# A change to a kernel

A Trainium2 kernel in raw Bass. Each change is traced through the code before it is run; then its result is given, and at the end why.

## The inputs

The reference program's inputs, by name, type and shape:

~~~text
x: float32 [16, 56, 512]
ctx_4096: float32 [16, 1500, 512]
L0_xattn_Wq: float32 [512, 512]
L0_xattn_bq: float32 [512]
L0_xattn_Wk: float32 [512, 512]
L0_xattn_bk: float32 [512]
L0_ffn_gate_w: float32 [16, 512]
L0_ffn_bias: float32 [16]
L0_ffn_Wg: float32 [16, 256, 512]
L0_ffn_Wu: float32 [16, 256, 512]
L0_ffn_Wd: float32 [16, 512, 256]
L0_ffn_Sg: float32 [256, 512]
L0_ffn_Su: float32 [256, 512]
L0_ffn_Sd: float32 [512, 256]
~~~

## The kernel

This version passes the check below. Parts that the changes do not touch are left out, as marked.

~~~python
import concourse.bass as bass
from concourse import mybir
from contextlib import ExitStack
import numpy as np
BATCH, TEXT, DIM = 16, 56, 512
CTX = 1500
EXPERTS, INNER, TOPK = 16, 256, 4
P = 128
KD = DIM // P
KI = INNER // P
PAIRS = BATCH // 2
HALF = P // 2
PAIR_TOKENS = 2 * TEXT
TOKENS = BATCH * TEXT
ROW_TILE = 125
ROW_TILES = CTX // ROW_TILE
SHIFT = P - ROW_TILE
GROUPS = 3
PER_GROUP = ROW_TILES // GROUPS
CHUNKS = 3
CHUNK = CTX // CHUNKS
SCALE = float(DIM) ** -0.5
EPS = 1e-5
REGION = 1024
TILES_MAX = -(-TOKENS // P)
DUMP = EXPERTS * REGION
WFREE = KD * 2 * INNER + KI * DIM
UP = KD * 2 * INNER
ROW = DIM + EXPERTS
SETS = 3
THIRDS = 3
# ... lines 32 to 40 stand in the diff
C_STEP = C_DUMP + TOPK
C_TOK = C_STEP + 1
C_THR = C_TOK + 1
C_ALL = C_THR + TILES_MAX
class Chain:
    def __init__(self, eng, sem):
        self.eng, self.sem, self.base, self.n = eng, sem, 0, 0
    def mark(self, ins):
        ins.then_inc(self.sem, 1)
        self.n += 1
    def link(self, ins):
        self.mark(ins)
        self.eng.wait_ge(self.sem, self.base + self.n)
    def body(self, start, i, per):
        self.base, self.n = start + i * per, 0
    def now(self):
        return self.base + self.n
def moe_attention_kernel(nc, x, ctx, ctx_t, wq, bq, wk, bk, gate_t, gate_b, experts, shared,
# ... lines 59 to 61 left out
    i32, u32 = mybir.dt.int32, mybir.dt.uint32
    ALU, ACT, AX = mybir.AluOpType, mybir.ActivationFunctionType, mybir.AxisListType
# ... lines 64 to 68 left out
    with es:
        def sb(name, shape, dt=fp32):
            return es.enter_context(nc.sbuf_tensor(name, shape, dt))
        def sem(name):
            return es.enter_context(nc.semaphore(name))
        def before(name, shape, later):
            with nc.sbuf_tensor(name, shape, fp32) as first:
                pass
            left = int(np.prod(shape[1:]))
            seconds = []
# ... lines 79 to 86 stand in the diff
            with nc.sbuf_tensor("ctx_cols", [P, KD * 2 * CTX], fp32) as ctx_cols:
                with nc.sbuf_tensor("w_qk", [P, 2 * KD * DIM], fp32) as w_qk:
                    pass
                with nc.sbuf_tensor("w_qk_rest", [P, 2 * KD * DIM - WFREE], fp32):
                    with nc.sbuf_tensor("shared_hi", [P, WFREE], f32r) as shared_hi:
# ... lines 92 to 95 left out
        sb("w_rest", [P, GROUPS * 2 * PER_GROUP * DIM + 2 * KD * CTX + 2 * KD * DIM - 3 * SETS * WFREE])
# ... lines 97 to 100 left out
        with nc.sbuf_tensor("shared_raw", [P, WFREE], fp32) as shared_raw:
# ... lines 102 to 118 left out
        zt_hi, zt_lo = (v[:, :].rearrange("p (k n) -> p k n", k=KI) for v in (zt_hi_cols, zt_lo_cols))
        probs_t, (y_sb,) = before("probs_t", [P, ROW_TILES * P], (("y_sb", 2 * DIM, fp32),))
# ... lines 121 to 163 left out
        token = sb("token", [P, PAIRS])
        token_over = sb("token_over", [P, PAIRS, TILES_MAX])
        token_parts = sb("token_parts", [P, PAIRS, 2])
        lists = sb("lists", [P, LISTS, 2])
# ... lines 168 to 177 stand in the diff
        above = sb("above", [P, EXPERTS, TILES_MAX])
        n_tiles = sb("n_tiles", [P, EXPERTS])
        active = sb("active", [P, EXPERTS])
        tiles_upto = sb("tiles_upto", [P, EXPERTS])
# ... lines 182 to 189 left out
        is_turn = sb("is_turn", [P, EXPERTS])
        is_turn_e = sb("is_turn_e", [P, EXPERTS])
        first_t = sb("first_t", [P, 1])
# ... lines 193 to 198 stand in the diff
        share_t = sb("share_t", [P, THIRDS])
        ready_t = sb("ready_t", [P, THIRDS])
        thirds_t = sb("thirds_t", [P, 1])
        all_thirds = sb("all_thirds", [P, 1])
        all_turns = sb("all_turns", [P, 1])
        last_turn = sb("last_turn", [P, 1])
        is_first = sb("is_first", [P, 1])
        odd_t = sb("odd_t", [P, 1])
        halves = sb("halves", [P, TILES // 2])
        half_at = sb("half_at", [P, TILES // 2])
        none16 = sb("none16", [P, EXPERTS])
        tables = sb("tables", [P, TABLES])
        plan = sb("plan", [1, TABLES * TILES], i32)
        take_at = [sb(f"take_at{i}", [P, 1], i32) for i in range(2)]
        add_at = [sb(f"add_at{i}", [P, 1], i32) for i in range(2)]
        taken = [sb(f"taken{i}", [P, ROW]) for i in range(2)]
        taken_w = sb("taken_w", [P, 2])
        taken_hi = sb("taken_hi", [P, KD, P], f32r)
        taken_lo = sb("taken_lo", [P, KD, P], f32r)
        ident = cst[:, C_ID:C_ID + P]
        iota16 = cst[:, C_IOTA:C_IOTA + EXPERTS]
        valid = cst[:, C_VALID:C_VALID + 1]
        scores = es.enter_context(nc.psum_tensor("scores", [P, CHUNKS, 512], fp32))
        b3, b4, b5, b6, b7 = (es.enter_context(nc.psum_tensor(n, [P, 512], fp32))
                              for n in ("b3", "b4", "b5", "b6", "b7"))
        x0_loaded, x_loaded, pad_loaded, c_loaded = sem("x0_loaded"), sem("x_loaded"), sem("pad_loaded"), sem("c_loaded")
        w_loaded, b_loaded, sh_loaded = [sem(f"w_loaded{k}") for k in range(KD)], sem("b_loaded"), sem("sh_loaded")
        shared_loaded = sem("shared_loaded")
        cols_loaded = [sem(f"cols_loaded{k}") for k in range(KD)]
        rows_loaded = [sem(f"rows_loaded{g}") for g in range(GROUPS)]
        cols_used, rows_used = sem("cols_used"), sem("rows_used")
        init_ready, init_stored = sem("init_ready"), sem("init_stored")
        var_ready, rstd_ready, xn_ready = sem("var_ready"), sem("rstd_ready"), sem("xn_ready")
        xt_ready, xnt_ready = sem("xt_ready"), sem("xnt_ready")
        fold_ready, folded, g_ready, gt_ready = (sem("fold_ready"), sem("folded"), sem("g_ready"),
                                                         sem("gt_ready"))
        scores_ready, bias_ready, probs_ready = sem("scores_ready"), sem("bias_ready"), sem("probs_ready")
        pt_ready, ptt_ready, attended_ready = sem("pt_ready"), sem("ptt_ready"), sem("attended_ready")
        x1_ready, h_ready, ht_ready, htt_ready = sem("x1_ready"), sem("h_ready"), sem("ht_ready"), sem("htt_ready")
        gate_ready, gexp_ready, mask_ready = (sem("gate_ready"), sem("gexp_ready"), sem("mask_ready"))
# ... lines 239 to 246 stand in the diff
        take_named, add_named = sem("take_named"), sem("add_named")
        tt_ready, taken_hi_ready, taken_lo_ready, w_ready = (sem(n) for n in ("tt_ready", "taken_hi_ready",
                                                                              "taken_lo_ready", "w_ready"))
        gu_ready, half_ready, gated_ready, z_rows_ready = (sem(n) for n in ("gu_ready", "half_ready", "gated_ready",
                                                                           "z_rows_ready"))
        zt_ready, zt_hi_ready, zt_lo_ready = sem("zt_ready"), sem("zt_hi_ready"), sem("zt_lo_ready")
        yt_ready, ysb_ready = sem("yt_ready"), sem("ysb_ready")
        folded_half = sem("folded_half")
        waited = sem("waited")
        dve_step, pool_step = sem("dve_step"), sem("pool_step")
        block = es.enter_context(nc.Block())
        def settle(eng):
            eng.sem_inc(waited, 1)
        def pair_of(turn):
            return (turn + PAIRS - 1) % PAIRS
        def load_x(eng, turn):
            for b in range(2):
                at = pair_of(turn) if isinstance(turn, int) else turn - 1
# ... lines 265 to 267 left out
        def skip_of(turn):
            return SHIFT if isinstance(turn, int) and turn == 0 else 0
        def rows_in(turn):
            return ROW_TILE + skip_of(turn)
        fold_banks = (scores[:, 0, :], scores[:, 1, :], scores[:, 2, :], b6[:, :])
        probs_slots = probs[:, :].rearrange("p (n c q) -> p n c q", n=CHUNKS, q=P)
        probs_of_rows = probs_slots[:, :, :, SHIFT:]
        wq_sb = w_qk[:, 0:KD * DIM].rearrange("p (k n) -> p k n", k=KD)
        wk_sb = w_qk[:, KD * DIM:].rearrange("p (k n) -> p k n", k=KD)
        def entry(eng, table, at, most):
# ... lines 278 to 285 stand in the diff
                sp.dma_start(wq_sb[:, k, :], wq[:, k, :]).then_inc(w_loaded[k], 16)
                sp.dma_start(wk_sb[:, k, :], wk[:, k, :]).then_inc(w_loaded[k], 16)
            load_x(sp, 0)
            load_x(sp, 1)
            def load_cols(r, k):
                sp.dma_start(ctx_cols[:, k * 2 * CTX:(k + 1) * 2 * CTX],
                             ctx_t[bass.ds(r, 1), k, :, :].rearrange("a p n -> (a p) n")).then_inc(cols_loaded[k], 16)
            def load_rows(r, g, skip=0):
                for b in range(2):
                    rows = ctx_flat[bass.ds(r * (2 * CTX) + (b * CTX - skip * ROW_TILES), P * ROW_TILES), :]
# ... lines 296 to 305 left out
            sp.dma_start(h_rows[TOKENS:TOKENS + P, :], zero_rows[:]).then_inc(init_stored, 16)
# ... lines 307 to 319 left out
            def load_raw(k):
                e = entry(sp, T_LOAD, k, EXPERTS - 1)
                at = k % SETS * WFREE if isinstance(k, int) else sp.snap(k % SETS * WFREE, min_val=0,
                                                                        max_val=(SETS - 1) * WFREE)
                sp.dma_start(w_raw[:, bass.ds(at, WFREE)],
                             experts[bass.ds(e, 1), :, :].rearrange("a p n -> (a p) n")).then_inc(raw_loaded, 16)
                sp.wait_ge(raw_loaded, (k + 1) * 16)
                sp.sem_inc(raw_ready, THIRDS)
            for t in range(SHARED):
# ... lines 329 to 334 left out
                sp.dma_start(taken[t % 2][:, :], h_rows[t * P:(t + 1) * P, :]).then_inc(shared_taken[t % 2], 16)
            sp.wait_ge(plan_ready, 1)
# ... lines 337 to 341 left out
            n_turns = sp.value_load(plan[0:1, T_TURNS:T_TURNS + 1], min_val=TOPK, max_val=EXPERTS)
            with sp.Fori(SETS, n_turns) as k:
                sp.wait_ge(lo_ready, (k - (SETS - 1)) * THIRDS)
                settle(sp)
                load_raw(k)
        @block.gpsimd
        def _(pool):
# ... lines 349 to 354 stand in the diff
                               ).then_inc(added[i], 16)
            def power(i):
                pool.wait_ge(var_ready, i + 1)
                nc.gpsimd.tensor_tensor(rstd[:], var_eps[:], neg_half[:], ALU.pow).then_inc(rstd_ready, 1)
            power(0)
            power(1)
            with pool.Fori(1, PAIRS - 1) as p:
                power(p * 2)
# ... lines 363 to 368 stand in the diff
                    y_sb[:, t % 2 * DIM:(t % 2 + 1) * DIM], None, compute_op=ALU.add).then_inc(added[t % 2], 16)
            def gather(t, i):
                pool.wait_ge(take_named, t - (SHARED - 1))
                settle(pool)
                pool.wait_ge(tt_ready, t - 1)
                settle(pool)
                nc.gpsimd.indirect_dma_start(
                    taken[i][:, :], None, h_rows[:, :], bass.IndirectOffsetOnAxis(ap=take_at[i][:, 0:1], axis=0)
# ... lines 377 to 389 stand in the diff
                    None, compute_op=ALU.add).then_inc(added[i], 16)
            pool.wait_ge(shared_named, 1)
            power(2 * PAIRS - 1)
# ... lines 393 to 399 left out
            pool.wait_ge(plan_ready, 1)
            n_inner = inner_pairs(pool)
            gather(SHARED, 1)
            gather(SHARED + 1, 0)
            add_shared(4)
            gather(SHARED + 2, 1)
            gather(SHARED + 3, 0)
# ... lines 407 to 412 stand in the diff
                    gather(t + 5, k)
                    add(t, 1 - k)
            t = n_inner * 2 + (SHARED - 2)
            gather(t + 5, 0)
            for k in range(6):
                add(t + k, 1 - k % 2)
            for i in range(2):
                pool.wait_ge(added[i], n_inner * 16 + 48 + (SHARED + 1 - i) // 2 * 16)
        @block.tensor
        def _(pe):
            def transposes(bank, src):
                for k in range(KD):
                    last = nc.tensor.transpose(bank[:, k * P:(k + 1) * P], src[:, k * P:(k + 1) * P], ident)
                return last
            def x_transpose(p, bank):
                pe.wait_ge(xn_ready, p + 1)
                transposes(bank, xn).then_inc(xt_ready, 1)
            def fold():
                for k in range(KD):
                    pe.wait_ge(w_loaded[k], 32)
                    for m, bank in enumerate(fold_banks):
                        last = nc.tensor.matmul(bank, wq_sb[:, k, m * P:(m + 1) * P], wk_sb[:, k, :],
                                                start=(k == 0), stop=(k == KD - 1))
                        if k == KD - 1:
                            last.then_inc(fold_ready, 1)
                pe.wait_ge(b_loaded, 32)
                for m in range(KD):
                    for k in range(KD):
                        last = nc.tensor.matmul(b7[:, m:m + 1], wk_sb[:, k, m * P:(m + 1) * P], bq_sb[:, k:k + 1],
                                                start=(k == 0), stop=(k == KD - 1))
                for k in range(KD):
                    last = nc.tensor.matmul(b7[:, KD:KD + 1], bq_sb[:, k:k + 1].to_broadcast([P, P]),
                                            bk_sb[:, k:k + 1], start=(k == 0), stop=(k == KD - 1))
                last.then_inc(fold_ready, 1)
            def fold_c():
                for k in range(KD):
                    last = nc.tensor.matmul(b3[:, :], bk_sb[:, k:k + 1].to_broadcast([P, P]), wq_sb[:, k, :],
                                            start=(k == 0), stop=(k == KD - 1))
                last.then_inc(fold_ready, 1)
            def project(p):
                pe.wait_ge(xnt_ready, p + 1)
                for m in range(KD):
                    for k in range(KD):
                        last = nc.tensor.matmul(b7[:, m * P:(m + 1) * P], w_fold[:, k, m * P:(m + 1) * P],
                                                xn_t[:, k, :], start=(k == 0), stop=(k == KD - 1))
                last.then_inc(g_ready, 1)
            def score(p, k):
# ... lines 460 to 463 left out
                for n in range(CHUNKS):
                    for b in range(2):
                        at = (2 * k + b) * CTX + n * CHUNK
                        last = nc.tensor.matmul(scores[HALF * b:HALF * (b + 1), n, 0:CHUNK],
# ... lines 468 to 470 left out
                last.then_inc(cols_used, 1)
            def transpose_probs(p, g):
                bank = (b4, b5)[g % 2]
# ... lines 474 to 477 left out
                for c in range(PER_GROUP):
                    at, n = (g * PER_GROUP + c) * P + SHIFT - skip_of(p), rows_in(p)
                    last = nc.tensor.transpose(bank[0:n, c * P:(c + 1) * P], probs[:, at:at + n], ident)
                last.then_inc(pt_ready, 1)
            def attend(p, g):
                pe.wait_ge(ptt_ready, p * GROUPS + (g + 1))
                pe.wait_ge(rows_loaded[g], (p + 1) * 32)
                for c in range(PER_GROUP):
                    for b in range(2):
                        at = (g * PER_GROUP + c) * P + HALF * b
                        first, end = g + c == 0, g * PER_GROUP + c == ROW_TILES - 1
                        last = nc.tensor.matmul(b3[HALF * b:HALF * (b + 1), :],
# ... lines 490 to 492 left out
                last.then_inc(rows_used, 1)
            def h_transpose(r, bank):
                pe.wait_ge(h_ready, r + 1)
                transposes(bank, h).then_inc(ht_ready, 1)
            def gate(r, bank):
                pe.wait_ge(htt_ready, r + 1)
                for k in range(KD):
                    last = nc.tensor.matmul(bank[:, 0:EXPERTS], h_t_now[:, k, :], gate_sb[:, k, :],
                                            start=(k == 0), stop=(k == KD - 1))
                last.then_inc(gate_ready, 1)
# ... lines 503 to 507 left out
            def fill_lists(r):
                pe.wait_ge(spread_ready, r + 1)
                for e in range(EXPERTS):
                    at = 2 * EXPERTS + e * 2 * TILES_MAX
                    last = nc.tensor.matmul(scores[:, 0, at:at + 2 * TILES_MAX], spread[:, e, :],
                                            named[:, e, :, :].rearrange("p j c -> p (j c)"), start=True, stop=True)
                last.then_inc(lists_ready, 1)
            def lay_tables():
                pe.wait_ge(tables_ready, 1)
                for i in range(TABLES):
# ... lines 518 to 523 stand in the diff
            x_transpose(0, b5)
            pe.wait_ge(folded, 1)
            project(0)
            fold_c()
# ... lines 528 to 572 left out
            def taken_transpose(t, i):
                pe.wait_ge(gathered[i], (t - SHARED) // 2 * 16 + 16)
                settle(pe)
                transposes(b4, taken[i]).then_inc(tt_ready, 1)
            def shared_transpose(t):
                pe.wait_ge(shared_taken[t % 2], t // 2 * 16 + 16)
                transposes(b4, taken[t % 2]).then_inc(tt_ready, 1)
            def part(bank, a, w, at, k, n, start=False, stop=False):
                return nc.tensor.matmul(bank, a[:, k, :], w[:, bass.ds(at + k * n, n)], start=start, stop=stop)
# ... lines 582 to 587 left out
            def up_lo(t, i, hi, at):
                pe.wait_ge(taken_lo_ready, t + 1)
                settle(pe)
                for k in range(KD):
                    last = part(tile_banks[i][:, :], taken_lo, hi, at, k, 2 * INNER, stop=(k == KD - 1))
                last.then_inc(gu_ready, 1)
            def z_transpose(t):
                pe.wait_ge(z_rows_ready, t + 1)
                settle(pe)
                for i in range(KI):
                    last = nc.tensor.transpose(b5[:, i * P:(i + 1) * P], z_rows[:, i * P:(i + 1) * P], ident)
                last.then_inc(zt_ready, 1)
# ... lines 600 to 615 stand in the diff
                return turn, pe.snap(turn % SETS * WFREE, min_val=0, max_val=(SETS - 1) * WFREE)
            def split_turn(turn):
                pe.wait_ge(lo_ready, turn * THIRDS + THIRDS)
                settle(pe)
# ... lines 620 to 623 left out
            pe.wait_ge(shared_lo_ready, THIRDS)
# ... lines 625 to 650 left out
            lay_tables()
            down(3, 1, shared_hi, shared_lo, 0)
            up_hi(5, 1, shared_hi, shared_lo, 0)
            z_transpose(4)
# ... lines 655 to 661 stand in the diff
            down(5, 1, shared_hi, shared_lo, 0)
            pe.wait_ge(plan_ready, 1)
            n_inner = inner_pairs(pe)
            t = SHARED
            turn, at = turn_of(t)
            taken_transpose(t, 1)
            split_turn(turn)
            up_hi(t, 1, w_hi, w_lo, at)
            z_transpose(t - 1)
            up_lo(t, 1, w_hi, at)
# ... lines 672 to 674 left out
            split_turn(turn)
            up_hi(t + 1, 0, w_hi, w_lo, after)
            was, now = pe.alloc_register("pe_was"), pe.alloc_register("pe_now")
            pe.reg_mov(was, at)
# ... lines 679 to 684 stand in the diff
                    z_transpose(t - 1)
                    up_lo(t, k, w_hi, held(now))
                    turn, after = turn_of(t + 1)
                    taken_transpose(t + 1, 1 - k)
# ... lines 689 to 691 left out
                    pe.reg_mov(was, now)
                    pe.reg_mov(now, after)
# ... lines 694 to 700 left out
        def _(act):
            def copy_x_t(p, bank):
                act.wait_ge(xt_ready, p + 1)
                nc.scalar.copy(xn_t[:].rearrange("p k n -> p (k n)"), bank[:, :]).then_inc(xnt_ready, 1)
# ... lines 705 to 714 left out
            def copy_h_t(r, bank):
                act.wait_ge(ht_ready, r + 2)
                nc.scalar.copy(h_t_now[:].rearrange("p k n -> p (k n)"), bank[:, :]).then_inc(htt_ready, 1)
            def store_h(r):
                act.wait_ge(weights_ready, r + 1)
                settle(act)
                for b in range(2):
                    at = r * PAIR_TOKENS + b * TEXT
                    if not isinstance(r, int):
                        at = act.snap(at, min_val=0, max_val=TOKENS - TEXT)
                    act.dma_start(h_rows[bass.ds(at, TEXT), :],
                                  h[HALF * b:HALF * b + TEXT, :]).then_inc(h_stored, 16)
            def gate_exp(r, bank):
                act.wait_ge(gate_ready, r + 1)
                nc.scalar.activation(g_exp[:], bank[:, 0:EXPERTS], ACT.Exp, scale=-1.0).then_inc(gexp_ready, 1)
            def store_acc(first, n):
                act.wait_ge(x1_ready, first + n)
                at = pair_of(first)
# ... lines 733 to 741 left out
            act.dma_start(gate_bias[:], gate_b.to_broadcast([P, EXPERTS])).then_inc(sh_loaded, 16)
            act.sem_inc(h_stored, 16)
            for m in range(2):
                act.wait_ge(fold_ready, m + 1)
                nc.scalar.copy(w_fold[:, m, :], scores[:, m, :]).then_inc(folded_half, 1)
# ... lines 747 to 752 left out
            for n in range(THIRDS):
                nc.scalar.copy(shared_hi[:, n * THIRD:(n + 1) * THIRD], shared_raw[:, n * THIRD:(n + 1) * THIRD]
                               ).then_inc(shared_hi_ready, 1)
# ... lines 756 to 769 left out
            def third_hi(at):
                nc.scalar.copy(w_hi[:, bass.ds(at, THIRD)], w_raw[:, bass.ds(at, THIRD)]).then_inc(hi_ready, 1)
# ... lines 772 to 775 left out
            def taken_to_hi(t):
                act.wait_ge(tt_ready, t + 1)
                settle(act)
                nc.scalar.copy(taken_hi[:].rearrange("p k n -> p (k n)"), b4[:, :]).then_inc(taken_hi_ready, 1)
            def half(t, i):
                act.wait_ge(gu_ready, t + 1)
                settle(act)
                nc.scalar.activation(half_tanh[:], tile_banks[i][:, 0:INNER], ACT.Tanh, scale=0.5).then_inc(half_ready, 1)
            def z_to_hi(t):
                act.wait_ge(zt_ready, t + 1)
                settle(act)
                nc.scalar.copy(zt_hi_cols[:], b5[:, 0:INNER]).then_inc(zt_hi_ready, 1)
            def keep_y(t, i):
                act.wait_ge(yt_ready, t + 1)
# ... lines 790 to 799 stand in the diff
                upto = entry(act, T_PIECES, t - SHARED, THIRDS * EXPERTS)
                with act.If_lt(done, upto):
                    act.wait_ge(yt_ready, t - 1)
                    settle(act)
                    with act.Fori(act.snap(done, min_val=0, max_val=THIRDS * EXPERTS), upto) as n:
                        thirds_hi(n)
                    act.reg_mov(done, upto)
# ... lines 807 to 824 left out
            keep_y(1, 1)
            z_to_hi(3)
            half(4, 0)
            taken_to_hi(5)
            keep_y(2, 0)
# ... lines 830 to 835 stand in the diff
            third_hi(0)
            z_to_hi(5)
            third_hi(THIRD)
            half(6, 0)
            third_hi(2 * THIRD)
            keep_y(4, 0)
            act.wait_ge(plan_ready, 1)
            n_inner = inner_pairs(act)
            taken_to_hi(SHARED)
            def step(t, i):
# ... lines 846 to 871 stand in the diff
            def normalise(i, src, dst, done):
                settle(dve)
                ch.link(nc.vector.bn_stats(stats[:], src))
                settle(dve)
# ... lines 876 to 878 left out
                nc.vector.tensor_scalar(dst, src, mean_var[:, 0:1], rstd[:], ALU.subtract, ALU.mult
# ... lines 880 to 916 left out
            def pick(r):
# ... lines 918 to 930 left out
                nc.vector.tensor_scalar(mask[:], picked[:], valid, None, ALU.mult).then_inc(mask_ready, 1)
# ... lines 932 to 961 left out
            def take_lists(r):
# ... lines 963 to 965 left out
                dve.wait_ge(dve_step, ch.now())
                dve.sem_inc(rank_read, 1)
# ... lines 968 to 978 left out
            for i in range(PAIRS):
                ch.link(nc.vector.tensor_scalar_add(token[:, i:i + 1], cst[:, C_TOK:C_TOK + 1],
                                                    float(i * PAIR_TOKENS)))
            ch.link(nc.vector.tensor_scalar(half_at[:], iota128[:, 0:TILES // 2], 2.0, 4.0, ALU.mult, ALU.add))
            ch.mark(nc.vector.tensor_scalar_add(iota_b[:], iota128[:], 1.0))
            ch.mark(nc.vector.tensor_scalar(upto[:], behind[:], -1.0, float(P - 1), ALU.mult, ALU.add))
            ch.link(nc.vector.tensor_scalar_add(dump_row[:], behind[:], float(TOKENS + P)))
            ch.link(nc.vector.tensor_scalar(early[:], upto[:], float(PAIR_TOKENS), float(TOKENS), ALU.is_lt, ALU.mult))
            ch.link(nc.vector.tensor_scalar(shared_place[:], cst[:, C_THR:C_ALL], upto[:], -float(PAIR_TOKENS), ALU.add,
# ... lines 988 to 996 stand in the diff
            ch.link(nc.vector.reduce_sum(token_parts[:, :, 0], token_over[:], axis=AX.X))
            ch.link(nc.vector.scalar_tensor_tensor(token_parts[:, :, 1], token_parts[:, :, 0], -float(P), token[:],
                                                   ALU.mult, ALU.add))
            ch.mark(nc.vector.tensor_scalar_add(token_parts[:, :, 1], token_parts[:, :, 1], float(P)))
# ... lines 1001 to 1029 left out
            for n in range(THIRDS):
                dve.wait_ge(shared_hi_ready, n + 1)
                nc.vector.tensor_tensor(shared_lo[:, n * THIRD:(n + 1) * THIRD], shared_raw[:, n * THIRD:(n + 1) * THIRD],
                                        shared_hi[:, n * THIRD:(n + 1) * THIRD], ALU.subtract
                                        ).then_inc(shared_lo_ready, 1)
            start, per = ch.now(), 32
            with dve.Fori(1, PAIRS - 1) as p:
# ... lines 1037 to 1039 left out
                enter(p - 1)
                take_lists(p - 1)
                assert ch.n == per, ch.n
            def list_rows():
# ... lines 1044 to 1057 stand in the diff
                                                cst[:, C_THR:C_ALL].unsqueeze(1).to_broadcast(wide), ALU.is_gt))
                ch.link(nc.vector.reduce_sum(n_tiles[:], above[:], axis=AX.X))
                ch.mark(nc.vector.tensor_scalar_min(active[:], n_tiles[:], 1.0))
                ch.link(nc.vector.tensor_tensor_scan(tiles_upto[:], none16[:], n_tiles[:], 0.0, ALU.add, ALU.add))
                ch.mark(nc.vector.tensor_tensor(tiles_below[:], tiles_upto[:], n_tiles[:], ALU.subtract))
                ch.link(nc.vector.tensor_tensor_scan(turns_upto[:], none16[:], active[:], 0.0, ALU.add, ALU.add))
                ch.link(nc.vector.tensor_tensor(turns_below[:], turns_upto[:], active[:], ALU.subtract))
            def find_turns():
                ch.mark(nc.vector.tensor_scalar(over[:], tiles_upto[:], upto[:], None, ALU.is_le))
# ... lines 1067 to 1076 left out
                ch.mark(nc.vector.reduce_sum(all_turns[:], active[:], axis=AX.X))
            def fill_tables():
                ch.link(nc.vector.tensor_tensor(is_turn_e[:], is_turn_e[:], iota16, ALU.mult))
                ch.mark(nc.vector.scalar_tensor_tensor(col_t[:], expert_t[:], float(TILES_MAX), upto[:], ALU.mult, ALU.add))
                ch.mark(nc.vector.tensor_tensor(size_t[:], end_t[:], first_t[:], ALU.subtract))
                ch.mark(nc.vector.tensor_tensor(done_t[:], upto[:], first_t[:], ALU.subtract))
                ch.mark(nc.vector.tensor_scalar_add(last_turn[:], all_turns[:], -1.0))
                ch.mark(nc.vector.tensor_scalar(all_thirds[:], all_turns[:], float(THIRDS), None, ALU.mult))
                ch.mark(nc.vector.tensor_tensor(is_first[:], first_t[:], upto[:], ALU.is_equal))
# ... lines 1086 to 1103 stand in the diff
                nc.vector.tensor_tensor(w_lo[:, bass.ds(at, THIRD)], w_raw[:, bass.ds(at, THIRD)],
                                        w_hi[:, bass.ds(at, THIRD)], ALU.subtract).then_inc(lo_ready, 1)
            done = dve.alloc_register("dve_thirds")
            dve.reg_mov(done, THIRDS)
            def more_thirds(t):
                upto_t = entry(dve, T_PIECES, t - SHARED, THIRDS * EXPERTS)
                with dve.If_lt(done, upto_t):
                    with dve.Fori(dve.snap(done, min_val=0, max_val=THIRDS * EXPERTS), upto_t) as n:
                        dve.wait_ge(hi_ready, n + 1)
                        settle(dve)
                        third_lo(dve.snap(n % (SETS * THIRDS) * THIRD, min_val=0, max_val=(SETS * THIRDS - 1) * THIRD))
                    dve.reg_mov(done, upto_t)
            def taken_to_lo(t):
                dve.wait_ge(taken_hi_ready, t + 1)
                settle(dve)
                nc.vector.tensor_tensor(taken_lo[:].rearrange("p k n -> p (k n)"), b4[:, :],
# ... lines 1120 to 1134 stand in the diff
                nc.vector.tensor_tensor(zt_lo_cols[:], b5[:, 0:INNER], zt_hi_cols[:], ALU.subtract
                                        ).then_inc(zt_lo_ready, 1)
            def silu_rows(t, i):
                gate_rows(t, i)
                dve.wait_ge(w_ready, t - (SHARED - 1))
                settle(dve)
                dve.wait_ge(gated_ready, t + 1)
                settle(dve)
                nc.vector.scalar_tensor_tensor(z_rows[:], gated_rows[:], taken_w[:, i:i + 1], tile_banks[i][:, INNER:], ALU.mult,
                                               ALU.mult).then_inc(z_rows_ready, 1)
            def shared_silu(t):
                gate_rows(t, t % 2)
                dve.wait_ge(gated_ready, t + 1)
                nc.vector.scalar_tensor_tensor(z_rows[:], gated_rows[:], 0.5, tile_banks[t % 2][:, INNER:], ALU.mult,
                                               ALU.mult).then_inc(z_rows_ready, 1)
            def gate_rows(t, i):
                dve.wait_ge(half_ready, t + 1)
                settle(dve)
                nc.vector.scalar_tensor_tensor(gated_rows[:], half_tanh[:], 1.0, tile_banks[i][:, 0:INNER], ALU.add,
                                               ALU.mult).then_inc(gated_ready, 1)
# ... lines 1155 to 1173 left out
            z_to_lo(2)
            count_tiles()
            find_turns()
            shared_silu(3)
            taken_to_lo(4)
            fill_tables()
            z_to_lo(3)
# ... lines 1181 to 1195 stand in the diff
            z_to_lo(5)
            dve.wait_ge(hi_ready, 2)
            third_lo(THIRD)
            shared_silu(6)
            dve.wait_ge(hi_ready, THIRDS)
            third_lo(2 * THIRD)
            n_inner = inner_pairs(dve)
            take_weight(SHARED, 1)
# ... lines 1204 to 1212 stand in the diff
            more_thirds(SHARED)
            step(SHARED, 1)
            with dve.Fori(0, n_inner + 1) as pair:
                for k in range(2):
                    step(pair * 2 + (SHARED + 1 + k), k)
            t = n_inner * 2 + (SHARED + 3)
            z_to_lo(t - 1)
            silu_rows(t, 0)
            z_to_lo(t)
# ... lines 1222 to 1275 left out
~~~

## The check

Each version is built for the chip and then run in the instruction-level simulator with its race detector on. The run must end, and the outputs must be finite and agree with the reference within bounds. A version can fail by a data race, a semaphore race, a deadlock, NaN or inf, wrong values, a read of memory that it has not written, or a refusal by the build. The simulator fills memory that was never written with NaN and refuses most reads of bytes that still belong to an earlier tile.

## Change 1, to the kernel above

~~~diff
--- before.py
+++ after.py
@@ -32,9 +32,11 @@
 THIRD = WFREE // THIRDS
 LISTS = EXPERTS * TILES_MAX
 TILES = 48
-TABLES = 8
+TABLES = 6
 SHARED = TOKENS // P
-T_TURNS, T_COL, T_EXPERT, T_PIECES, T_TURN, T_FIRST, T_LOAD, T_HALF = (i * TILES for i in range(TABLES))
+Y_BANKS = 3
+AHEAD = TILES + 4
+T_TURNS, T_PIECES, T_TURN, T_FIRST, T_LOAD, T_HALF = (i * TILES for i in range(TABLES))
 C_ID, C_TRI, C_IOTA, C_REGION = 0, P, 2 * P, 2 * P + EXPERTS
 C_VALID = C_REGION + EXPERTS
 C_DUMP = C_VALID + 1
@@ -79,8 +81,7 @@
             for part, n, dt in later:
                 seconds.append(sb(part, [P, n], dt))
                 left -= n
-            assert left >= 0
-            if left:
+            if left > 0:
                 sb(f"{name}_rest", [P, left])
             return first, seconds
         with nc.sbuf_tensor("ctx_rows", [P, GROUPS, 2, PER_GROUP * DIM], fp32) as ctx_rows:
@@ -168,10 +169,15 @@
         empty = sb("empty", [P, LISTS])
         raw_at = sb("raw_at", [P, LISTS])
         fill = sb("fill", [P, LISTS])
-        list_at = sb("list_at", [P, LISTS + EXPERTS], i32)
-        place_at = sb("place_at", [P, LISTS])
-        wrapped = sb("wrapped", [P, LISTS])
-        list_to = sb("list_to", [P, LISTS + EXPERTS], i32)
+        place_at = sb("place_at", [P, LISTS + EXPERTS])
+        place_t = sb("place_t", [P, P])
+        tile_picks = sb("tile_picks", [P, AHEAD])
+        expert_row = sb("expert_row", [P, AHEAD])
+        picked_w = sb("picked_w", [P, 2 * EXPERTS])
+        wrapped = sb("wrapped", [P, AHEAD])
+        empty_at = sb("empty_at", [P, AHEAD])
+        tile_at = sb("tile_at", [P, AHEAD], i32)
+        tile_to = sb("tile_to", [P, AHEAD], i32)
         behind = sb("behind", [P, 1])
         upto = sb("upto", [P, 1])
         dump_row = sb("dump_row", [P, 1])
@@ -193,6 +199,7 @@
         end_t = sb("end_t", [P, 1])
         expert_t = sb("expert_t", [P, 1])
         col_t = sb("col_t", [P, 1])
+        place_col = sb("place_col", [P, 1])
         turn_t = sb("turn_t", [P, 1])
         size_t = sb("size_t", [P, 1])
         done_t = sb("done_t", [P, 1])
@@ -239,8 +246,9 @@
         rank_ready, spread_ready, lists_ready, rank_read = (sem("rank_ready"), sem("spread_ready"), sem("lists_ready"),
                                                             sem("rank_read"))
         weights_ready, h_stored, acc_stored = sem("weights_ready"), sem("h_stored"), sem("acc_stored")
-        shared_hi_ready, shared_lo_ready, shared_named, list_named = (
-            sem("shared_hi_ready"), sem("shared_lo_ready"), sem("shared_named"), sem("list_named"))
+        shared_hi_ready, shared_lo_ready, shared_named = sem("shared_hi_ready"), sem("shared_lo_ready"), sem("shared_named")
+        places_ready, places_laid, places_kept = sem("places_ready"), sem("places_laid"), sem("places_kept")
+        picks_ready, tiles_picked, tiles_named = sem("picks_ready"), sem("tiles_picked"), sem("tiles_named")
         tables_ready, table_rows_ready, plan_ready = sem("tables_ready"), sem("table_rows_ready"), sem("plan_ready")
         raw_loaded, raw_ready, hi_ready, lo_ready = (sem(n) for n in ("raw_loaded", "raw_ready", "hi_ready", "lo_ready"))
         gathered, added, shared_taken = ([sem(f"{n}{i}") for i in range(2)] for n in ("gathered", "added", "shared_taken"))
@@ -278,8 +286,16 @@
             return eng.value_load(plan[0:1, bass.ds(at + table, 1)], min_val=0, max_val=most)
         def inner_pairs(eng):
             return eng.value_load(plan[0:1, T_HALF:T_HALF + 1], min_val=TOKENS * TOPK // P // 2 - 2, max_val=TILES // 2 - 2)
+        C_PICK, C_EXPERT = 2 * EXPERTS + 2 * LISTS, 2 * EXPERTS + 2 * LISTS + AHEAD
         tile_banks = (b6, b7)
-        y_banks = (b3[:, :], scores[:, 1, :])
+        y_ring = scores[:, :, :].rearrange("p n c -> p (n c)")
+        def y_bank(eng, t):
+            if isinstance(t, int) and t < SHARED:
+                return (b3[:, :], scores[:, 1, :])[t % 2]
+            at = (t + 1) % Y_BANKS * 512
+            if not isinstance(t, int):
+                at = eng.snap(at, min_val=0, max_val=(Y_BANKS - 1) * 512)
+            return y_ring[:, bass.ds(at, 512)]
         @block.sync
         def _(sp):
             for k in range(KD):
@@ -349,6 +365,7 @@
             nc.gpsimd.memset(neg_half[:], -0.5).then_inc(pool_step, 1)
             nc.gpsimd.memset(zero_rows[:], 0.0).then_inc(init_ready, 1)
             pool.wait_ge(pool_step, 1)
+            pool.sem_inc(add_named, SHARED)
             pool.wait_ge(init_ready, 1)
             for i in range(2):
                 pool.dma_start(out[TOKENS + i * HALF:TOKENS + (i + 1) * HALF, :], zero_rows[0:HALF, 0:DIM]
@@ -363,6 +380,7 @@
                 power(p * 2 + 1)
             power(2 * PAIRS - 2)
             def add_shared(t):
+                pool.wait_ge(added[t % 2], t // 2 * 16 + 16)
                 pool.wait_ge(ysb_ready, t + 1)
                 nc.gpsimd.indirect_dma_start(
                     out[:, :], bass.IndirectOffsetOnAxis(ap=shared_at[:, t:t + 1], axis=0),
@@ -377,13 +395,15 @@
                     ).then_inc(gathered[i], 16)
             def add(t, i):
                 first = entry(pool, T_FIRST, t - SHARED, TILES + SHARED)
-                pool.wait_ge(added[0], pool.snap((first + 1) // 2 * 16 + 16, min_val=16, max_val=16 * TILES))
+                pool.wait_ge(added[i], t // 2 * 16 + 16)
                 settle(pool)
-                pool.wait_ge(added[1], pool.snap(first // 2 * 16 + 16, min_val=16, max_val=16 * TILES))
-                settle(pool)
-                pool.wait_ge(add_named, t - (SHARED - 2))
+                nc.gpsimd.tensor_copy(add_at[i][:], tile_to[:, bass.ds(t - SHARED, 1)]).then_inc(add_named, 1)
+                others = first // 2 if i == 0 else (first + 1) // 2
+                pool.wait_ge(added[1 - i], pool.snap(others * 16 + 16, min_val=16, max_val=16 * TILES))
                 settle(pool)
                 pool.wait_ge(ysb_ready, t + 1)
+                settle(pool)
+                pool.wait_ge(add_named, t + 1)
                 settle(pool)
                 nc.gpsimd.indirect_dma_start(
                     out[:, :], bass.IndirectOffsetOnAxis(ap=add_at[i][:, 0:1], axis=0), y_sb[:, i * DIM:(i + 1) * DIM],
@@ -407,6 +427,7 @@
             add_shared(5)
             gather(SHARED + 4, 1)
             add_shared(6)
+            pool.wait_ge(tiles_named, 1)
             with pool.Fori(0, n_inner - 1) as pair:
                 for k in range(2):
                     t = pair * 2 + (SHARED + k)
@@ -518,6 +539,18 @@
                     last = nc.tensor.matmul(scores[0:1, 2, i * TILES:(i + 1) * TILES], tables[:, i:i + 1],
                                             ident[:, 0:TILES], start=True, stop=True)
                 last.then_inc(table_rows_ready, 1)
+                for at, column in ((C_PICK, place_col), (C_EXPERT, expert_t)):
+                    last = nc.tensor.matmul(scores[:, 0, at:at + AHEAD], column[:].to_broadcast([P, P]),
+                                            ident[:, 0:AHEAD], start=True, stop=True)
+                last.then_inc(picks_ready, 1)
+            def lay_places():
+                pe.wait_ge(plan_ready, 1)
+                pe.wait_ge(places_ready, 1)
+                nc.tensor.transpose(scores[:, 2, 0:P], place_at[:], ident).then_inc(places_laid, 1)
+            def pick_tiles():
+                pe.wait_ge(places_kept, 1)
+                nc.tensor.matmul(scores[:, 2, P:P + AHEAD], place_t[:], tile_picks[:], start=True, stop=True
+                                 ).then_inc(tiles_picked, 1)
             pe.sem_inc(ht_ready, 1)
             fold()
             pe.wait_ge(c_loaded, 16)
@@ -600,16 +633,19 @@
             def down(t, i, hi, lo, at):
                 pe.wait_ge(zt_hi_ready, t + 1)
                 settle(pe)
-                if not isinstance(t, int) or t > 1:
+                if not isinstance(t, int):
+                    pe.wait_ge(ysb_ready, t - 2)
+                    settle(pe)
+                elif t > 1:
                     pe.wait_ge(ysb_ready, t - 1)
-                    settle(pe)
+                bank = y_bank(pe, t)
                 for k in range(KI):
-                    part(y_banks[i], zt_hi, hi, at + UP, k, DIM, start=(k == 0))
-                    part(y_banks[i], zt_hi, lo, at + UP, k, DIM)
+                    part(bank, zt_hi, hi, at + UP, k, DIM, start=(k == 0))
+                    part(bank, zt_hi, lo, at + UP, k, DIM)
                 pe.wait_ge(zt_lo_ready, t + 1)
                 settle(pe)
                 for k in range(KI):
-                    last = part(y_banks[i], zt_lo, hi, at + UP, k, DIM, stop=(k == KI - 1))
+                    last = part(bank, zt_lo, hi, at + UP, k, DIM, stop=(k == KI - 1))
                 last.then_inc(yt_ready, 1)
             def turn_of(t):
                 turn = entry(pe, T_TURN, t - SHARED, EXPERTS - 1)
@@ -655,7 +691,9 @@
             fill_lists(last_pair)
             up_lo(5, 1, shared_hi, 0)
             shared_transpose(6)
+            lay_places()
             down(4, 0, shared_hi, shared_lo, 0)
+            pick_tiles()
             up_hi(6, 0, shared_hi, shared_lo, 0)
             z_transpose(5)
             up_lo(6, 0, shared_hi, 0)
@@ -679,6 +717,7 @@
             pe.reg_mov(now, after)
             def held(register):
                 return pe.snap(register, min_val=0, max_val=(SETS - 1) * WFREE)
+            pe.wait_ge(tiles_named, 1)
             with pe.Fori(0, n_inner + 1) as pair:
                 for k in range(2):
                     t = pair * 2 + (SHARED + 1 + k)
@@ -790,10 +829,10 @@
                 settle(act)
                 act.wait_ge(added[i], t // 2 * 16 + 16)
                 settle(act)
-                nc.scalar.copy(y_sb[:, i * DIM:(i + 1) * DIM], y_banks[i]).then_inc(ysb_ready, 1)
-            def name_add(t, i):
-                col = entry(act, T_COL, t - SHARED, LISTS + EXPERTS - 1)
-                nc.scalar.copy(add_at[i][:], list_to[:, bass.ds(col, 1)]).then_inc(add_named, 1)
+                nc.scalar.copy(y_sb[:, i * DIM:(i + 1) * DIM], y_bank(act, t)).then_inc(ysb_ready, 1)
+            def keep_places():
+                act.wait_ge(places_laid, 1)
+                nc.scalar.copy(place_t[:], scores[:, 2, 0:P]).then_inc(places_kept, 1)
             done = act.alloc_register("act_thirds")
             act.reg_mov(done, THIRDS)
             def more_thirds(t):
@@ -830,6 +869,7 @@
             z_to_hi(4)
             half(5, 1)
             taken_to_hi(6)
+            keep_places()
             keep_y(3, 1)
             act.wait_ge(rows_used, GROUPS * PAIRS)
             act.wait_ge(raw_ready, THIRDS)
@@ -846,26 +886,24 @@
                 z_to_hi(t - 1)
                 half(t, i)
                 taken_to_hi(t + 1)
-                keep_y(t - 2, i)
-                if not isinstance(t, int):
-                    name_add(t - 2, i)
+                if not isinstance(t, int) or t > SHARED:
+                    keep_y(t - 3, 1 - i)
                 more_thirds(t + 1)
-            act.wait_ge(list_named, 1)
             more_thirds(SHARED)
             step(SHARED, 1)
-            with act.Fori(0, n_inner + 1) as pair:
+            step(SHARED + 1, 0)
+            step(SHARED + 2, 1)
+            with act.Fori(0, n_inner) as pair:
                 for k in range(2):
-                    step(pair * 2 + (SHARED + 1 + k), k)
+                    step(pair * 2 + (SHARED + 3 + k), k)
             t = n_inner * 2 + (SHARED + 3)
             z_to_hi(t - 1)
             half(t, 0)
+            keep_y(t - 3, 1)
             keep_y(t - 2, 0)
-            name_add(t - 2, 0)
             keep_y(t - 1, 1)
-            name_add(t - 1, 1)
             z_to_hi(t)
             keep_y(t, 0)
-            name_add(t, 0)
         @block.vector
         def _(dve):
             ch = Chain(dve, dve_step)
@@ -988,9 +1026,8 @@
                                             ALU.add))
             ch.link(nc.vector.tensor_tensor(shared_place[:, 0:1], shared_place[:, 0:1], early[:], ALU.add))
             nc.vector.tensor_copy(shared_at[:], shared_place[:]).then_inc(shared_named, 1)
-            for rows in (list_at, list_to):
-                ch.mark(nc.vector.tensor_scalar(rows[:, LISTS:], dump_row[:].to_broadcast([P, EXPERTS]), -float(P), None,
-                                                ALU.add))
+            ch.mark(nc.vector.tensor_scalar(place_at[:, LISTS:], dump_row[:].to_broadcast([P, EXPERTS]), -float(P), None,
+                                            ALU.add))
             wide = [P, PAIRS, TILES_MAX]
             ch.link(nc.vector.tensor_tensor(token_over[:], token[:].unsqueeze(2).to_broadcast(wide),
                                             cst[:, C_THR:C_ALL].unsqueeze(1).to_broadcast(wide), ALU.is_ge))
@@ -1044,14 +1081,20 @@
                 ch.link(nc.vector.tensor_scalar(empty[:], lists[:, :, 0], 0.5, None, ALU.is_lt))
                 ch.mark(nc.vector.tensor_scalar(fill[:], empty[:], dump_row[:], -float(P), ALU.mult, ALU.add))
                 ch.link(nc.vector.scalar_tensor_tensor(raw_at[:], lists[:, :, 0], float(P), lists[:, :, 1], ALU.mult, ALU.add))
-                ch.mark(nc.vector.tensor_tensor(list_at[:, 0:LISTS], raw_at[:], fill[:], ALU.add))
-                ch.link(nc.vector.tensor_tensor(place_at[:], raw_at[:], fill[:], ALU.add))
-                ch.link(nc.vector.tensor_scalar(wrapped[:], place_at[:], float(PAIR_TOKENS), float(TOKENS), ALU.is_lt, ALU.mult))
-                ch.link(nc.vector.scalar_tensor_tensor(wrapped[:], empty[:], float(PAIR_TOKENS), wrapped[:], ALU.mult, ALU.add))
-                ch.mark(nc.vector.scalar_tensor_tensor(list_to[:, 0:LISTS], place_at[:], -float(PAIR_TOKENS), wrapped[:], ALU.add,
-                                                       ALU.add))
-                dve.wait_ge(dve_step, ch.now())
-                dve.sem_inc(list_named, 1)
+                nc.vector.tensor_tensor(place_at[:, 0:LISTS], raw_at[:], fill[:], ALU.add).then_inc(places_ready, 1)
+            def tile_rows():
+                dve.wait_ge(tiles_picked, 1)
+                places = scores[:, 2, P:P + AHEAD]
+                ch.mark(nc.vector.tensor_copy(tile_at[:], places))
+                ch.mark(nc.vector.tensor_scalar(wrapped[:], places, float(PAIR_TOKENS), float(TOKENS), ALU.is_lt, ALU.mult))
+                ch.link(nc.vector.tensor_scalar(empty_at[:], places, float(TOKENS), float(PAIR_TOKENS), ALU.is_ge, ALU.mult))
+                ch.link(nc.vector.tensor_tensor(wrapped[:], wrapped[:], empty_at[:], ALU.add))
+                nc.vector.scalar_tensor_tensor(tile_to[:], places, -float(PAIR_TOKENS), wrapped[:], ALU.add, ALU.add
+                                               ).then_inc(tiles_named, 1)
+            def keep_picks():
+                dve.wait_ge(picks_ready, 1)
+                nc.vector.tensor_scalar(tile_picks[:], scores[:, 0, C_PICK:C_PICK + AHEAD], upto[:], None, ALU.is_equal)
+                ch.mark(nc.vector.tensor_copy(expert_row[:], scores[:, 0, C_EXPERT:C_EXPERT + AHEAD]))
             def count_tiles():
                 wide = [P, EXPERTS, TILES_MAX]
                 ch.link(nc.vector.tensor_tensor(above[:], base[:].unsqueeze(2).to_broadcast(wide),
@@ -1086,18 +1129,17 @@
                 ch.link(nc.vector.tensor_scalar(halves[:], half_at[:], tiles_upto[:, EXPERTS - 1:EXPERTS], None, ALU.is_lt))
                 ch.mark(nc.vector.tensor_scalar(share_t[:], iota16[:, 1:1 + THIRDS], size_t[:], 1.0 / THIRDS, ALU.mult, ALU.mult))
                 ch.mark(nc.vector.tensor_scalar_add(done_t[:], done_t[:], 1.25))
-                ch.mark(nc.vector.tensor_tensor(tables[:, 1:2], col_t[:], first_t[:], ALU.subtract))
-                ch.mark(nc.vector.tensor_scalar_min(tables[:, 2:3], expert_t[:], float(EXPERTS - 1)))
-                ch.mark(nc.vector.tensor_tensor(tables[:, 4:5], turn_t[:], last_turn[:], ALU.min))
-                ch.mark(nc.vector.scalar_tensor_tensor(tables[:, 5:6], first_t[:], float(SHARED), is_first[:], ALU.add, ALU.mult))
-                ch.mark(nc.vector.reduce_sum(tables[:, 6:7], is_turn_e[:], axis=AX.X))
-                ch.mark(nc.vector.reduce_sum(tables[:, 7:8], halves[:], axis=AX.X))
+                ch.mark(nc.vector.tensor_tensor(place_col[:], col_t[:], first_t[:], ALU.subtract))
+                ch.mark(nc.vector.tensor_tensor(tables[:, 2:3], turn_t[:], last_turn[:], ALU.min))
+                ch.mark(nc.vector.scalar_tensor_tensor(tables[:, 3:4], first_t[:], float(SHARED), is_first[:], ALU.add, ALU.mult))
+                ch.mark(nc.vector.reduce_sum(tables[:, 4:5], is_turn_e[:], axis=AX.X))
+                ch.mark(nc.vector.reduce_sum(tables[:, 5:6], halves[:], axis=AX.X))
                 ch.link(nc.vector.tensor_copy(tables[:, 0:1], all_turns[:]))
                 ch.link(nc.vector.tensor_scalar(ready_t[:], share_t[:], done_t[:], None, ALU.is_le))
                 ch.link(nc.vector.reduce_sum(thirds_t[:], ready_t[:], axis=AX.X))
                 ch.link(nc.vector.scalar_tensor_tensor(thirds_t[:], turn_t[:], float(THIRDS), thirds_t[:], ALU.mult, ALU.add))
                 ch.link(nc.vector.tensor_scalar_add(thirds_t[:], thirds_t[:], float(THIRDS)))
-                ch.mark(nc.vector.tensor_tensor(tables[:, 3:4], thirds_t[:], all_thirds[:], ALU.min))
+                ch.mark(nc.vector.tensor_tensor(tables[:, 1:2], thirds_t[:], all_thirds[:], ALU.min))
                 dve.wait_ge(dve_step, ch.now())
                 dve.sem_inc(tables_ready, 1)
             def third_lo(at):
@@ -1120,15 +1162,15 @@
                                         taken_hi[:].rearrange("p k n -> p (k n)"), ALU.subtract
                                         ).then_inc(taken_lo_ready, 1)
             def name_take(t, i):
-                col = entry(dve, T_COL, t - SHARED, LISTS + EXPERTS - 1)
-                nc.vector.tensor_copy(take_at[i][:], list_at[:, bass.ds(col, 1)]).then_inc(take_named, 1)
+                nc.vector.tensor_copy(take_at[i][:], tile_at[:, bass.ds(t - SHARED, 1)]).then_inc(take_named, 1)
             def take_weight(t, i):
                 dve.wait_ge(gathered[i], (t - SHARED) // 2 * 16 + 16)
                 settle(dve)
                 dve.wait_ge(z_rows_ready, t - 1)
                 settle(dve)
-                e = entry(dve, T_EXPERT, t - SHARED, EXPERTS - 1)
-                nc.vector.tensor_copy(taken_w[:, i:i + 1], taken[i][:, bass.ds(e + DIM, 1)]).then_inc(w_ready, 1)
+                nc.vector.scalar_tensor_tensor(picked_w[:, i * EXPERTS:(i + 1) * EXPERTS], iota16, expert_row[:, bass.ds(t - SHARED, 1)],
+                                               taken[i][:, DIM:ROW], ALU.is_equal, ALU.mult, accum_out=taken_w[:, i:i + 1]
+                                               ).then_inc(w_ready, 1)
             def z_to_lo(t):
                 dve.wait_ge(zt_hi_ready, t + 1)
                 settle(dve)
@@ -1181,15 +1223,17 @@
             enter(last_pair)
             dve.wait_ge(table_rows_ready, 1)
             nc.vector.tensor_copy(plan[:], scores[0:1, 2, 0:TABLES * TILES]).then_inc(plan_ready, 1)
+            keep_picks()
             shared_silu(4)
             taken_to_lo(5)
             z_to_lo(4)
             take_lists(last_pair)
             list_rows()
-            dve.wait_ge(plan_ready, 1)
-            name_take(SHARED, 1)
             shared_silu(5)
             taken_to_lo(6)
+            tile_rows()
+            dve.wait_ge(dve_step, ch.now())
+            name_take(SHARED, 1)
             name_take(SHARED + 1, 0)
             dve.wait_ge(hi_ready, 1)
             third_lo(0)
@@ -1204,9 +1248,9 @@
             name_take(SHARED + 2, 1)
             taken_to_lo(SHARED)
             def step(t, i):
+                z_to_lo(t - 1)
                 take_weight(t + 1, 1 - i)
                 name_take(t + 3, 1 - i)
-                z_to_lo(t - 1)
                 silu_rows(t, i)
                 taken_to_lo(t + 1)
                 more_thirds(t + 1)
~~~

### Trace

1. Hunks in order.
- Constants: TABLES 8→6, Y_BANKS=3, AHEAD=52, no T_COL or T_EXPERT.
- `before`: the assert becomes `if left > 0`.
- SBUF: int lists dropped; place_at, place_t, tile_picks, expert_row, picked_w, wrapped, empty_at, tile_at, tile_to and place_col arrive.
- Semaphores: list_named out; places_*, picks_ready, tiles_picked and tiles_named in.
- `y_bank`: a ring over scores banks 0-2 from tile 7 on.
- Pool: add_named seeded with 7, new waits in `add_shared` and `add`.
- PE: picks in `lay_tables`, `lay_places`, `pick_tiles`, ring `down`.
- ACT: `keep_places`, `keep_y` one step later, two peeled steps.
- DVE: `tile_rows`, `keep_picks`, tables renumbered, new `take_weight`, `z_to_lo` moved first.

2. Shapes. TILES_MAX=7, LISTS=112, so place_at has 112+16=128 columns and its transpose is 128x128. `place_t[:]` as stationary gives out[p,j] = sum over c of place_at[p,c]*picks[c,j], which is place_at[p, place_col[j]]. C_PICK=32+224=256 and C_EXPERT=308 end at 360, inside a 512-column bank and past the lists, which end at 256. The plan takes 6*48=288 columns of bank 2. SBUF growth: about 2404 bytes come, 1920 plus 392 go; the growth is small. The removed assert only lets later tensors extend into fresh space.

3. Does every place keep its value? Real places are tokens below 896; empty ones are 896+behind. For an empty one `empty_at` adds 112, cancelling the -112. For a token below 112, wrapped adds 896. Both match the removed lines. A tile past the end has a column of 112 or more; a column above 127 would match no partition and give 0, but the gathers reach only a few tiles beyond the count. The largest index with n_inner=22 is name_take(56), column 49, below 52.

4. Who writes each operand before its read? place_at tail: `ch.mark` in setup. Head: `places_ready`, which PE waits for. tile_picks has no increment of its own, but the increment of `places_ready` follows it on DVE, whose queue the Trainium skill's PSUM page calls strict FIFO; moreover the next instruction's mark is covered by the links in `list_rows`. place_t: `places_kept`. expert_row and tile_at: `dve.wait_ge(dve_step, ch.now())` before `name_take(SHARED, 1)` covers both marks. tile_to: `tiles_named`, waited by Pool before its loop. place_col and expert_t: marked, and waited before `sem_inc(tables_ready, 1)`. These close.

5. Bank 2. The DVE copy into plan ends with `plan_ready`, which `lay_places` awaits. ACT reads columns 0-127; `pick_tiles` awaits `places_kept`. DVE reads 128-179 after `tiles_picked`. Tile 7 has ring offset 8%3=2, so it returns to this bank; PE waits `tiles_named` before the loop that holds it, and that increment sits on DVE's last read of the bank.

6. Bank 0. PE writes picks in `lay_tables`; DVE reads them in `keep_picks`. Could `fill_lists(last_pair)` write the bank meanwhile, given that `enter(last_pair)` precedes `keep_picks`? PE first passes `z_transpose(4)`, which needs z_rows_ready 5 from `shared_silu(4)`, issued by DVE after `keep_picks`. That closes. Could `enter(last_pair)`, which follows tables_ready, itself read scores bank 0 while PE writes picks? The body of `enter` is left out. `count_tiles` needs base finished earlier, so some rank read already happened before it; no printed line shows a PSUM read in `enter`. This stays an open risk.

7. Ring. Dynamic `down(t)` waits ysb_ready t-2, so tiles through t-3 are copied, the former holder of the bank. t=7: bank 2. t=8: bank 0, needs 6. t=9: bank 1, needs 7, so shared tile 5 in scores[:,1] is copied. `down(6)` stays in b3. ACT: step 7 keeps none, step 8 keeps 5 (i=1), step 9 keeps 6 (i=0), the loop at t=10 keeps 7 (i=1). The last trip, t=2n+9, keeps 2n+6; the tail keeps 2n+7, 2n+8, 2n+9, 2n+10. Parities and counts agree. Two successive ring tiles never share a bank, so PE writes one while ACT reads another.

8. Deadlock at the handover. PE: fill_lists, up_lo(5), shared_transpose(6), lay_places, down(4), pick_tiles. DVE reaches `places_ready` after z_to_lo(4) and take_lists, needing only fill_lists. ACT passes half(5) and taken_to_hi(6) before `keep_places`; both have their PE producers ahead of lay_places. down(4) needs ysb_ready 3, from `keep_y(2)`, earlier on ACT. DVE does silu(5) and taken_to_lo(6) before waiting for picks. No cycle.

9. Steady state. down(t-1) in trip t needs keep_y(t-4), in ACT step t-1. keep_y(t-3) needs add(t-5), which follows gather(t) on Pool; that needs the transpose of t-2 and name_take(t), both earlier. `z_to_lo(t-1)` placed first needs z_to_hi(t-1), whose z_transpose precedes PE's taken_transpose(t+1). No cycle.

10. Pool. add(7): added[1] awaits 64 = 16 initial + tiles 1,3,5. add(8): added[0] awaits 80 = 16 + tiles 0,2,4,6. Each completed wait frees add_at[i]. add_named 7+1=8 meets t+1, so the DMA reads a finished index. `others` counts odd tiles below first as first//2 and even ones as (first+1)//2; correct. One DMA per semaphore is in flight. The final count for i=0 is 16+64+(n+2)*16, equal to n*16+48+64.

11. take_weight: inputs are SBUF tensors starting at partition 0, with a pointer scalar; is_equal then mult leaves one nonzero, and the accumulator should sum to the weight. Expert 16 past the end gives 0. gather(t+3) awaits name_take(t+3), which follows take_weight(t+1) on DVE, so taken[i] is not overwritten early. The Trainium skill does not say which operation this instruction accumulates with; add is the ordinary reading.

12. Weighing: no printed line yields a fault. The riskiest new access is tile 7's write into bank 2, closed by `pe.wait_ge(tiles_named, 1)`. The remaining doubts are the unseen body of `enter` beside the picks in bank 0, and the accumulator. The forecast is a pass.

Verdict before the run: it passes the check (chance of passing: 69 in 100).

### Result

The version passed the check. It also gave the right result on a Trainium2 chip.

## Why change 1 passed

A near version failed with a data race:

~~~text
RaceCondition: Single-core race (core 0)
WRITE(picked_w) without proper synchronization with prior op WRITE(picked_w) which is DVE instruction #457, but this WRITE is only synchronized with DVE instructions through #456.
[cut]
~~~

From that version to this one:

~~~diff
--- before.py
+++ after.py
@@ -174,5 +174,5 @@
         tile_picks = sb("tile_picks", [P, AHEAD])
         expert_row = sb("expert_row", [P, AHEAD])
-        picked_w = sb("picked_w", [P, EXPERTS])
+        picked_w = sb("picked_w", [P, 2 * EXPERTS])
         wrapped = sb("wrapped", [P, AHEAD])
         empty_at = sb("empty_at", [P, AHEAD])
@@ -1169,5 +1169,5 @@
                 dve.wait_ge(z_rows_ready, t - 1)
                 settle(dve)
-                nc.vector.scalar_tensor_tensor(picked_w[:], iota16, expert_row[:, bass.ds(t - SHARED, 1)],
+                nc.vector.scalar_tensor_tensor(picked_w[:, i * EXPERTS:(i + 1) * EXPERTS], iota16, expert_row[:, bass.ds(t - SHARED, 1)],
                                                taken[i][:, DIM:ROW], ALU.is_equal, ALU.mult, accum_out=taken_w[:, i:i + 1]
                                                ).then_inc(w_ready, 1)
~~~

`take_weight` now runs `scalar_tensor_tensor`, which writes a full product to `picked_w` besides `taken_w`. That scratch write is where it could most easily have broken.

`take_weight(t + 1)` stands before `silu_rows(t)` in `step(t)`. Its wait `dve.wait_ge(z_rows_ready, t - 1)` then asks for t increments, so `silu_rows(t - 1)` has finished. That one had waited `w_ready` for `take_weight(t - 1)`. At `t = SHARED`, though, the last of these increments is that of `shared_silu(6)`, issued before `take_weight(SHARED, 1)`, so nothing yet waits for `take_weight(SHARED)`: its `w_ready` is awaited only in the later `silu_rows(SHARED)`.

With one `picked_w` of EXPERTS columns, `take_weight(SHARED)` and `take_weight(SHARED + 1)` write the same bytes with no such wait. The message reports a WRITE on `picked_w` synchronized only through #456 while the prior write is #457. It does not name the tiles; consecutive `take_weight` calls are the likely pair. The slice `picked_w[:, i * EXPERTS:(i + 1) * EXPERTS]` puts neighbours in different halves, and a half returns after two tiles, when the z_rows/w chain covers it. `taken_w[:, i:i + 1]` alternates in the same way.

The rule, that two DVE writes to the same bytes need proper synchronization between them, comes from the message. No printed line reads `picked_w`, so on a chip the overlap is probably harmless; not run.

The trace in hindsight. The forecast was right. No step examined `picked_w`; step 11 checked inputs, accumulator and `taken` but not this output, so the place the near run points at was missed.

Step 8 is false in "needing only fill_lists": `z_to_lo(4)` also waits for `zt_hi_ready` 5. ACT's `z_to_hi(4)`, issued before `half(5, 1)`, supplies it, so the absence of a cycle stands.

Step 1 is loose in saying that `place_at` and `wrapped` arrive: both existed before and are resized, as the byte count in step 2 treats them.

The other counts recompute: 2404, 1920 and 392 bytes, column 49, ring banks 2, 0, 1, waits 64 and 80.

Step 6 rested on the left-out `enter`, and step 11 on ordinary reading of `accum_out` and an unprinted `expert_t`. The pass shows no detected race on bank 0 and acceptable weights in the simulator; the chip result separately supports the values there.

To carry over. When a plain copy becomes an instruction with `accum_out`, trace its full-size scratch output too: find the wait that orders each write after the previous write to the same slot, on the same engine.
